# A change to a kernel

A Trainium2 kernel in raw Bass. Each change is traced through the code before it is run; then its result is given, and at the end why.

## The inputs

From the reference program:

~~~python
kernel_name = 'mk_perceiver_d1_seqx_r2_0c1513'
~~~

The reference program's inputs, by name, type and shape:

~~~text
x: float32 [16, 64, 512]
ctx_1024: float32 [16, 512, 512]
L0_xattn_Wq: float32 [512, 512]
L0_xattn_bq: float32 [512]
L0_xattn_Wk: float32 [512, 512]
L0_xattn_bk: float32 [512]
L0_xattn_Wv: float32 [512, 512]
L0_xattn_bv: float32 [512]
L0_xattn_Wo: float32 [512, 512]
L0_xattn_bo: float32 [512]
L0_attn_Wqkvg: float32 [2048, 512]
L0_attn_bqkvg: float32 [2048]
L0_attn_wave_frequency: float32 [16]
L0_attn_wave_damping: float32 [16]
L0_attn_wave_phase: float32 [16]
L0_attn_field_coupling: float32 [16, 16]
L0_attn_Wout: float32 [512, 512]
L0_attn_bout: float32 [512]
L0_ffn_W1: float32 [2048, 512]
L0_ffn_b1: float32 [2048]
L0_ffn_W2: float32 [512, 2048]
L0_ffn_b2: float32 [512]
~~~

## The kernel

This version passes the check below. Parts that the changes do not touch are left out, as marked.

~~~python
from contextlib import ExitStack
from concourse import bass, mybir
F32 = mybir.dt.float32
F32R = mybir.dt.float32r
I8 = mybir.dt.int8
ALU = mybir.AluOpType
ACT = mybir.ActivationFunctionType
AX = mybir.AxisListType
P = 128
B, T, D = 16, 64, 512
S = 512
SC = S // P
H = 16
HD = D // H
E8 = 8
G = 1024
FF = 2048
NT = B * T // P
DC = D // P
FC = FF // P
# ... lines 21 to 30 left out
NC = G // P
CT = NC + 1
def perceiver_kernel(nc, x, ctx, wq, wk, wv, woT, bo, wgT, bg, freq, damp, phase, coup, woutT, bout, w1T, w2T, b2,
                     small, out):
    st = ExitStack()
    with st:
        def sb(name, shape, dt=F32):
            return st.enter_context(nc.sbuf_tensor(name, shape, dt))
        def sem(name):
            return st.enter_context(nc.semaphore(name))
# ... lines 41 to 59 left out
        def f(ap):
            return ap.bitcast(F32)
# ... lines 62 to 69 left out
        lag_lo = sb("lag_lo", [P, T], F32R)
        lag_none = sb("lag_none", [P, T])
        rnorm = sb("rnorm", [P, H])
        mix_hi = sb("mix_hi", [P, P], F32R)
        mix_lo = sb("mix_lo", [P, P], F32R)
# ... lines 75 to 81 stand in the diff
        ln_ve = sb("ln_ve", [P, 3 * NT])
        ln_rs = sb("ln_rs", [P, 3 * NT])
        ln_nb = sb("ln_nb", [P, 3 * NT])
        neg_half = sb("neg_half", [P, 1])
        half_pi = sb("half_pi", [P, 1])
        b1c = sb("b1c", [P, FC])
        bqg = sb("bqg", [P, 2, DC])
# ... lines 89 to 97 left out
        wabs = sb("wabs", [P, 8])
        winv = sb("winv", [P, 4])
        (ctxr,), (wgraw,), (qfT, conv), (wst,) = region(
            [("ctxr", [P, 4, SC, D], F32)],
# ... lines 102 to 113 stand in the diff
             ("wv_hi", [P, DC, D], F32R), ("wv_lo", [P, DC, D], F32R)],
            [("toe_hi", [P, H, P], F32R), ("toe_lo", [P, H, P], F32R), ("woutraw", [P, DC, D], F32),
             ("bias_o", [P, D], F32)],
            [("wave_hi", [P, DC, B * T], F32R), ("wave_lo", [P, DC, B * T], F32R)])
        (m1_hi, m1_lo), (mt_hi, mt_lo), (wgq_hi, wgq_lo), (wout_hi, wout_lo) = region(
            [("m1_hi", [P, DC, D], F32R), ("m1_lo", [P, DC, D], F32R)],
            [("mt_hi", [P, 4, S], F32R), ("mt_lo", [P, 4, S], F32R)],
            [("wgq_hi", [P, DC, D], F32R), ("wgq_lo", [P, DC, D], F32R)],
            [("wout_hi", [P, DC, D], F32R), ("wout_lo", [P, DC, D], F32R)])
        (wkraw, wqraw), (qT,), (wgg_hi, wgg_lo) = region(
            [("wkraw", [P, DC, D], F32), ("wqraw", [P, DC, D], F32)],
            [("qT", [P, DC, B * T], F32)],
            [("wgg_hi", [P, DC, D], F32R), ("wgg_lo", [P, DC, D], F32R)])
        ((wvo_hi, wvo_lo, s_t, work, prob, at, amsb, amt_hi, amt_lo, qs),
         (k_raw, v_raw),
         (dep_hi, dep_lo, bkb, bvb),
# ... lines 130 to 137 stand in the diff
             ("bkb", [P, D], F32), ("bvb", [P, D], F32)],
            [("cvt_hi", [P, 2, D], F32R), ("cvt_lo", [P, 2, D], F32R), ("gate", [P, 2, D], F32),
             ("bias_2", [P, D], F32), ("w1s", [P, 2, DC, P], F32R), ("w2s", [P, 2, D], F32R),
             ("g32", [P, 2, D], F32), ("g_hi", [P, 2, D], F32R), ("g_lo", [P, 2, D], F32R)],
# ... lines 142 to 153 stand in the diff
        consts, par_in, tpos_ok = sem("consts"), sem("par_in"), sem("tpos_ok")
        ln_stats, ln_var, ln_rstd, ln_ready, xn_turned, xt_hi_ok, xt_lo_ok = map(sem, (
            "ln_stats", "ln_var", "ln_rstd", "ln_ready", "xn_turned", "xt_hi_ok", "xt_lo_ok"))
        m1_ps, m1_hi_ok, m1_lo_ok, wvo_ps, wvo_hi_ok, wvo_lo_ok = map(sem, (
            "m1_ps", "m1_hi_ok", "m1_lo_ok", "wvo_ps", "wvo_hi_ok", "wvo_lo_ok"))
        sums_ok, sumq_ok, qbias_ps, qbias_ok, u_ps, ctok_sum, ctok_ok, xbias_ps, xbias_ok, xres_ok = map(sem, (
            "sums_ok", "sumq_ok", "qbias_ps", "qbias_ok", "u_ps", "ctok_sum", "ctok_ok", "xbias_ps", "xbias_ok",
            "xres_ok"))
        abs_ok, abssum_ps, scale_ok, scaled_ok, tern_ok = map(sem, (
            "abs_ok", "abssum_ps", "scale_ok", "scaled_ok", "tern_ok"))
        q_ps, q_ok = sem("q_ps"), sem("q_ok")
        sp_u, lag_put, arg_ok, cos_ok, dec_ok, kern_ok, norm_ps, norm_ok = map(sem, (
# ... lines 166 to 177 stand in the diff
            "k_ps", "v_ps", "kb_ok", "kact_ok", "kfeat_ok", "vb_ok", "dep_ok", "dep_hi_ok", "dep_lo_ok"))
        wq_ps, qact_ok, qf_ok, wg_ps, gate_ok, qg_ok = map(sem, (
            "wq_ps", "qact_ok", "qf_ok", "wg_ps", "gate_ok", "qg_ok"))
        conv_odd_ok = sem("conv_odd_ok")
        toe_zero, toe_in, lag_ok, conv_ps, conv_ok, conv_turned, cvt_hi_ok, cvt_lo_ok, mixed, wave_ok, \
            wave_hi_ok, wave_lo_ok = map(sem, (
                "toe_zero", "toe_in", "lag_ok", "conv_ps", "conv_ok", "conv_turned", "cvt_hi_ok", "cvt_lo_ok",
                "mixed", "wave_ok", "wave_hi_ok", "wave_lo_ok"))
        wout_hi_ok, wout_lo_ok, bout_ok, out_ps, x2_ok, b2_ok = map(sem, (
            "wout_hi_ok", "wout_lo_ok", "bout_ok", "out_ps", "x2_ok", "b2_ok"))
        w1s_ok, w2s_ok, up_ps, gelu_ok, g_hi_ok, g_lo_ok, down_used, last_down, final_ok = map(sem, (
# ... lines 189 to 191 left out
        def rows(w):
            return w.rearrange("(c p) n -> p c n", p=P)
        def dep_view(buf, h):
            return buf[:, :, :].rearrange("p n (c h e) -> p n c h e", c=DC, h=H)[:, :, :, h, :]
        def token(t):
            return slice(t * P, t * P + P)
# ... lines 198 to 202 left out
            return n % DC, n // DC
        def q_bank(n):
# ... lines 205 to 210 stand in the diff
        def w_place(k, at):
            return at if k < 4 else at.rearrange("p (c n) -> p c n", c=4)
# ... lines 213 to 222 left out
        def ln2_xn(t):
            return xn[:, t % 2 if t >= 4 else 0, :]
        def piece(n):
            return n % DC, half(n // DC)
# ... lines 227 to 233 stand in the diff
        block = st.enter_context(nc.Block())
        @block.sync
        def _(sp):
            def first_loads(o):
                sp.dma_start(wqraw[:, o, :], rows(wq)[:, o, :]).then_inc(wqk_in[o], 16)
                sp.dma_start(wkraw[:, o, :], rows(wk)[:, o, :]).then_inc(wqk_in[o], 16)
                if o == 0:
                    sp.dma_start(cols[:, :, :], small[0]).then_inc(small_in, 16)
                    for n, a in enumerate((freq, damp, phase)):
                        sp.dma_start(wpar[:, n, :], a.partition_broadcast(P)).then_inc(par_in, 16)
                    sp.dma_start(cpl[0:H, :], coup).then_inc(par_in, 16)
                sp.dma_start(resid[:, 2 * o:2 * o + 2, :], x_v[:, 2 * o:2 * o + 2, :]).then_inc(x_in[o], 16)
            def abs_load(k):
                if k >= 3:
                    sp.wait_ge(abs_ok, k - 2)
                sp.dma_start(w_place(k, wab[:, k % 3, :]), w_chunk(k)).then_inc(wab_in[k % 3], 16)
            def ternary_load(k):
                sp.dma_start(w_place(k, wst[:, k % 4, :]), w_chunk(k)).then_inc(wst_in[k % 4], 16)
            for o in range(DC):
                first_loads(o)
            for k in range(3):
                abs_load(k)
# ... lines 256 to 274 stand in the diff
                    for m, part in enumerate((lag_hi, lag_lo)):
# ... lines 276 to 283 stand in the diff
            sp.dma_start(bvb[:, :], bg[1].partition_broadcast(P)).then_inc(kvb_in, 16)
            for k in range(2 * DC):
                if k < 4:
                    sp.wait_ge(wg_lo_ok[w_slot(k)], DC)
                else:
                    sp.wait_ge(tern_ok, k - 3)
                ternary_load(k)
            sp.wait_ge(v_ps, NT)
            sp.wait_ge(lag_put, 64)
# ... lines 293 to 306 left out
        def _(pool):
            steps = [0]
            def link(ins):
                steps[0] += 1
                ins.then_inc(pool_step, 1)
                pool.wait_ge(pool_step, steps[0])
            link(pool.memset(ident[:, :], 0.0))
            pool.affine_select(out=ident[:, :], in_=ident[:, :], compare_op=ALU.not_equal, fill=1.0, base=0,
                               pattern=[[-1, P]], channel_multiplier=1).then_inc(consts, 1)
            pool.memset(neg_half[:, :], -0.5).then_inc(consts, 1)
# ... lines 317 to 324 stand in the diff
            pool.wait_ge(tpos_ok, 2)
            pool.iota(tpos[:, NC:CT], pattern=[[1, 1]], base=T - 1, channel_multiplier=-1,
# ... lines 327 to 330 left out
            pool.tensor_scalar(tpos[:, :], tpos[:, :], 0.0, None, ALU.max).then_inc(tpos_ok, 1)
# ... lines 332 to 344 left out
            def attn_bias(t):
                if 0 <= t < NT:
                    pool.wait_ge(xbias_ok, 1)
                    pool.wait_ge(ln_ready, t + 1)
                    pool.tensor_tensor(resid[:, t, :], resid[:, t, :], xn[:, 1, :], ALU.add).then_inc(xres_ok, 1)
            def split_q(pair, b):
                if 0 <= pair < NT:
                    if pair:
                        pool.wait_ge(mt_used, 2 * DC * (pair - 1) + DC * (b + 1))
                    pool.wait_ge(q_ok, DC if pair < NT // 2 else 2 * DC)
                    src = qT[:, :, (2 * pair + b) * T:(2 * pair + b + 1) * T]
                    hi = qs[:, :, b, b * T:b * T + T]
                    lo = qs[:, :, b, (1 - b) * T:(1 - b) * T + T]
# ... lines 358 to 379 stand in the diff
            pool.wait_ge(k_ps, NT)
            pool.wait_ge(v_ps, NT)
            for m, buf in enumerate((toe_hi, toe_lo)):
                for q in range(2):
                    if m or q:
                        pool.wait_ge(toe_zero, 2 * m + q)
                    pool.memset(f(buf[q * T:q * T + T, :, q * T:q * T + T]), 0.0).then_inc(toe_zero, 1)
            pool.wait_ge(toe_zero, 4)
            pool.wait_ge(bout_in, 16)
            for t in range(NT):
                pool.tensor_tensor(resid[:, t, :], resid[:, t, :], bias_o[:, :], ALU.add).then_inc(bout_ok, 1)
# ... lines 391 to 416 left out
        def _(act):
# ... lines 418 to 466 left out
            abs_part(3)
            q_part(3)
# ... lines 469 to 475 stand in the diff
            abs_part(5)
            q_part(5)
# ... lines 478 to 480 left out
            def split_hi(n, hi, a, b):
                act.wait_ge(wg_in[n], 16)
                act.activation(hi[:, a:b, :], wgraw[:, w_slot(n), a:b, :], ACT.Copy).then_inc(wg_hi_ok[n], b - a)
            for i in range(NT + 1):
                def mt_hi_part(j):
                    g = 2 * DC * i + j
                    if i < NT:
                        act.wait_ge(ctx_turned, g + 1)
# ... lines 489 to 514 stand in the diff
                        if p:
                            act.wait_ge(exp_ok, p)
                            act.wait_ge(topk, 8 * p - 6)
                        to = slice(par * T, par * T + T)
                        act.activation(s_t[to, :], bank[2 + par][(1 - par) * T:(2 - par) * T, :],
                                       ACT.Copy).then_inc(cross_ok, 1)
                def keep_exp(p):
                    if 0 <= p < NT:
                        act.wait_ge(nmax_ok, p + 1)
# ... lines 524 to 539 stand in the diff
                            act.wait_ge(att_ps, p - (p == NT - 1))
# ... lines 541 to 559 stand in the diff
                if i == 2:
                    wvo_hi_part(3)
# ... lines 562 to 564 left out
                p = i - 4
                if 0 <= p < 4:
# ... lines 567 to 610 stand in the diff
            ln2_apply(7)
            xt_part(NT + 6, 6, ln2_bank(6))
            xt_part(NT + 7, 7, ln2_bank(7))
            def scale_part(k):
# ... lines 615 to 617 left out
                act.activation(v, v, ACT.Copy, scale=winv[:, 2 + k // 4:3 + k // 4]).then_inc(scaled_ok, 1)
            for t in range(NT):
# ... lines 620 to 624 left out
                act.activation(xn[:, t % 2, :], k_raw[:, t, :], ACT.Exp).then_inc(kact_ok, 1)
# ... lines 626 to 628 left out
                act.wait_ge(dep_ok, t + 1)
# ... lines 630 to 636 stand in the diff
                act.activation(qfT[:, c, tokens], bank[4 + n % 4][:, :], ACT.Relu, bias=bqg[:, 0, c:c + 1],
# ... lines 638 to 694 left out
        def _(dve):
# ... lines 696 to 771 left out
            for part in (PI_HI, PI_MID, PI_LO):
                link(dve.scalar_tensor_tensor(out=targ[:, :, :], in0=turns[:, :, :], scalar=-part,
                                              in1=targ[:, :, :], op0=ALU.mult, op1=ALU.add))
            absolute(targ[:, :, :], targ[:, :, :]).then_inc(arg_ok, 1)
            dve.wait_ge(cexp_ok, 1)
            link(dve.reciprocal(rinv[0:H, 0:1], rsum[0:H, :]))
# ... lines 778 to 784 stand in the diff
                dve.wait_ge(u_ps, 1)
# ... lines 786 to 789 left out
            def xbias_sum():
                dve.wait_ge(wo_in, 16)
# ... lines 792 to 854 left out
            def split_lo(n, lo, hi):
                for c in range(DC):
                    dve.wait_ge(wg_hi_ok[n], c + 1)
                    dve.tensor_tensor(lo[:, c, :], wgraw[:, w_slot(n), c, :], f(hi[:, c, :]),
                                      ALU.subtract).then_inc(wg_lo_ok[n], 1)
            def add_att(p):
                dve.wait_ge(xres_ok, p + 1)
                dve.wait_ge(att_ps, p + 1)
                dve.wait_ge(rinv_ok, p + 1)
                dve.scalar_tensor_tensor(out=resid[:, p, :], in0=att_bank(p)[:, :], scalar=rinv[:, p:p + 1],
                                         in1=resid[:, p, :], op0=ALU.mult, op1=ALU.add).then_inc(x1_ok, 1)
# ... lines 866 to 868 left out
            for i in range(NT + 1):
# ... lines 870 to 875 left out
                def top8(p, k):
                    if 0 <= p < NT:
# ... lines 878 to 884 left out
                        dve.match_replace(work[:, :], mx8[:, k, :], src[:, :], GONE).then_inc(topk, 1)
                def sum_rows(p, par):
                    if 0 <= p < NT:
                        rows64 = slice(par * T, par * T + T)
                        dve.wait_ge(cross_ok, 2 * p + 1 + par)
# ... lines 890 to 900 stand in the diff
                        dve.tensor_tensor(amt_part(p, 1), bank[7][:, :], f(amt_part(p, 0)),
                                          ALU.subtract).then_inc(amt_lo_ok, 1)
                mt_lo_part(0)
                if i == 1:
# ... lines 905 to 912 stand in the diff
                sum_rows(i - 1, 1)
                mt_lo_part(2)
                if 0 <= i - 1 < NT:
                    dve.wait_ge(scores_ok, 2 * i)
# ... lines 917 to 939 left out
                if i >= 3:
                    add_att(i - 3)
                p = i - 1
                if 0 <= p < NT:
                    dve.wait_ge(kept_ok, p + 1)
# ... lines 945 to 965 stand in the diff
            dve.wait_ge(att_ps, NT)
            def deposit(t):
                dve.wait_ge(dep_hi_ok, t + 1)
                dve.tensor_tensor(dep_lo[:, t, :], xn[:, t % 2, :], f(dep_hi[:, t, :]),
                                  ALU.subtract).then_inc(dep_lo_ok, 1)
            for t in range(NT):
                feat = xn[:, t % 2, :]
                dve.wait_ge(k_ps, t + 1)
                dve.tensor_tensor(k_raw[:, t, :], bank[2 * (t % 2)][:, :], bkb[:, :], ALU.add).then_inc(kb_ok, 1)
# ... lines 975 to 1063 left out
        def _(pe):
# ... lines 1065 to 1068 left out
            def turn(to, tile):
                for c in range(DC):
                    ins = pe.transpose(to[:, token(c)], tile[:, token(c)], ident[:, :])
                return ins
            def m1_step(o):
                pe.wait_ge(wqk_in[o], 32)
                for e in range(DC):
                    ins = pe.matmul(bank[e][:, :], wqraw[:, o, token(e)], wkraw[:, o, :], start=(o == 0),
                                    stop=(o == DC - 1))
                    if o == DC - 1:
                        ins.then_inc(m1_ps, 1)
            def turn_first(t):
                pe.wait_ge(ln_ready, t + 1)
                if t >= 4:
                    pe.wait_ge(xt_lo_ok, t - 1)
# ... lines 1084 to 1090 stand in the diff
            pe.wait_ge(sums_ok, DC)
            pe.wait_ge(xt_lo_ok, 1)
            for e in range(DC):
                pe.matmul(bank[4][:, e:e + 1], sum_k[:, token(e)], ones[:, :], start=True, stop=True)
            pe.matmul(bank[4][:, DC:DC + 1], bqk1[:, :].to_broadcast([P, P]), ones[:, :], start=True,
                      stop=True).then_inc(qbias_ps, 1)
            def q_product(n):
# ... lines 1098 to 1102 left out
                for e in range(DC):
                    if n == 0:
                        pe.wait_ge(m1_lo_ok, e + 1)
                    ins = three(q_bank(n)[:, :], m1_hi[:, e, token(d)], m1_lo[:, e, token(d)], xt_hi[:, e, half(h)],
# ... lines 1107 to 1140 left out
            def wvo_step(d, vs):
# ... lines 1142 to 1151 left out
                for v in vs:
                    ins = pe.matmul(wvo_bank(d)[:, :], wvraw[:, v, token(d)], woraw[:, v, :], start=(v == 0),
# ... lines 1154 to 1176 left out
            def k_product(t):
# ... lines 1178 to 1182 left out
                for d in range(DC):
                    if t == 0:
                        pe.wait_ge(wg_lo_ok[0], d + 1)
                    ins = three(bank[2 * (t % 2)][:, :], xt_hi[:, d, token(t)], xt_lo[:, d, token(t)], wk_hi[:, d, :],
                                wk_lo[:, d, :], d == 0, d == DC - 1)
                ins.then_inc(k_ps, 1)
            def v_product(t):
                if t >= 2:
                    pe.wait_ge(vb_ok, t - 1)
                if t == 0:
                    pe.wait_ge(x1_ok, NT - 1)
                for d in range(DC):
                    if t == 0:
                        pe.wait_ge(wg_lo_ok[1], d + 1)
                    ins = three(bank[2 * (t % 2) + 1][:, :], xt_hi[:, d, token(t)], xt_lo[:, d, token(t)],
                                wv_hi[:, d, :], wv_lo[:, d, :], d == 0, d == DC - 1)
                ins.then_inc(v_ps, 1)
            for i in range(NT + 1):
                def chunk(j):
# ... lines 1202 to 1208 stand in the diff
                        if g >= 4:
                            pe.wait_ge(mt_lo_ok, g - 3 if early else g - 1)
# ... lines 1211 to 1217 stand in the diff
                        pair, par, d = g // (2 * DC), g // DC % 2, g % DC
                        pe.wait_ge(mt_lo_ok, g + 1)
                        if d == 0:
                            pe.wait_ge(qs_ok, 4 * pair + 2 * par + 2)
                            if g == 0:
                                pe.wait_ge(q_ok, 2 * DC)
                            if pair:
                                pe.wait_ge(scores_ok, 2 * pair - 1 + par)
# ... lines 1226 to 1259 stand in the diff
                            pe.wait_ge(amt_lo_ok, pair + 1)
                            if pair == NT - 2:
                                pe.wait_ge(mt_lo_ok, 2 * DC * NT)
                            elif pair:
                                pe.wait_ge(x1_ok, min(pair, NT - 2))
                        for d in steps:
                            ins = three(att_bank(pair)[:, :], amt_part(pair, 0)[:, token(d)],
                                        amt_part(pair, 1)[:, token(d)], wvo_hi[:, d, :], wvo_lo[:, d, :], d == 0,
                                        d == DC - 1)
                        if steps[-1] == DC - 1:
                            ins.then_inc(att_ps, 1)
                def turn_prob(pair):
                    if 0 <= pair < NT:
                        pe.wait_ge(kept_ok, pair + 1)
# ... lines 1274 to 1280 stand in the diff
                g0 = 2 * DC * i
                ahead = 3 if i < 2 else 2
# ... lines 1283 to 1289 left out
                if i == 2:
                    turn_prob(0)
# ... lines 1292 to 1305 stand in the diff
                    continue
# ... lines 1307 to 1353 stand in the diff
            project(7, (0, 1, 2, 3))
            k_product(1)
# ... lines 1356 to 1364 left out
            def features(to, hi, lo, n):
                c, tokens = piece(n)
                for d in range(DC):
                    ins = three(to, hi[:, d, token(c)], lo[:, d, token(c)], xt_hi[:, d, tokens], xt_lo[:, d, tokens],
# ... lines 1369 to 1383 left out
            def wave_out(t):
# ... lines 1385 to 1391 left out
                for c in range(DC):
                    ins = three(bank[4 + t % 2][:, :], wave_hi[:, c, token(t)], wave_lo[:, c, token(t)],
# ... lines 1394 to 1404 left out
            for n in range(2 * DC + 1):
                if n < 2 * DC:
# ... lines 1407 to 1415 left out
                    for k in range(4):
                        ins = pe.transpose(bank[n % 2][:, token(k)], conv[:, 4 * h + k, token(c)], ident[:, :])
# ... lines 1418 to 1431 left out
            def down(n):
# ... lines 1433 to 1438 left out
                for k in range(4):
# ... lines 1440 to 1444 left out
                    ins = pe.matmul(to, g_hi[:, n % 2, token(k)], w2s[:, n % 2, :], start=False, stop=(c == FC - 1))
# ... lines 1446 to 1449 left out
            for n in range(2 * FC + 1):
                if n < 2 * FC:
# ... lines 1452 to 1455 left out
                    for d in range(DC):
                        pe.matmul(bank[n % 2][:, :], w1s[:, n % 2, d, :], xt_lo[:, d, half(n // FC)], start=(d == 0),
                                  stop=False)
                        ins = pe.matmul(bank[n % 2][:, :], w1s[:, n % 2, d, :], xt_hi[:, d, half(n // FC)],
# ... lines 1460 to 1465 left out
def kernel(x, ctx_1024, L0_xattn_Wq, L0_xattn_bq, L0_xattn_Wk, L0_xattn_bk, L0_xattn_Wv, L0_xattn_bv, L0_xattn_Wo,
# ... lines 1467 to 1494 left out
    ins = {}
    for name, v in arrays.items():
        arrays[name] = v = np.ascontiguousarray(v)
        ins[name] = nc.dram_tensor(name, v.shape, mybir.dt.from_np(v.dtype), kind="ExternalInput").ap()
    out = nc.dram_tensor("out", (B, T, D), F32, kind="ExternalOutput").ap()
    small = [ins.pop(n) for n in ("attn_bias_cols", "b1_cols", "wave_bias_cols")]
    perceiver_kernel(nc, small=small, out=out, **ins)
    r = run_bass_kernel_spmd(nc, [arrays], core_ids=[0])
    return r.results[0]["out"]
~~~

## The check

Each version is built for the chip and then run in the instruction-level simulator with its race detector on. The run must end, and the outputs must be finite and agree with the reference within bounds. A version can fail by a data race, a semaphore race, a deadlock, NaN or inf, wrong values, a read of memory that it has not written, or a refusal by the build. The simulator fills memory that was never written with NaN and refuses most reads of bytes that still belong to an earlier tile.

## Change 1, to the kernel above

~~~diff
--- before.py
+++ after.py
@@ -75,7 +75,6 @@
         ident = sb("ident", [P, P])
         ones = sb("ones", [P, 1])
         mask8 = sb("mask8", [P, E8])
-        fold = sb("fold", [P, T])
         xn = sb("xn", [P, 2, D])
         ln_s = sb("ln_s", [P, 3 * NT, 6])
         ln_mv = sb("ln_mv", [P, 3 * NT, 2])
@@ -102,12 +101,11 @@
             [("wgraw", [P, 4, DC, D], F32)],
             [("qfT", [P, DC, B * T], F32), ("conv", [P, NT, D], F32)],
             [("wst", [P, 4, FF], F32)])
-        (nat_hi, nat_lo), \
-            (early_hi, xn4, early_lo, xn2, targ, tdec, habs, cpr, wpar, wtmp, cpl, tpos), \
+        (ctx2,), \
+            (xn6, targ, tdec, habs, cpr, wpar, wtmp, cpl, tpos), \
             (wk_hi, wk_lo, wv_hi, wv_lo), (toe_hi, toe_lo, woutraw, bias_o), (wave_hi, wave_lo) = region(
-            [("nat_hi", [P, 2, SC, D], F32R), ("nat_lo", [P, 2, SC, D], F32R)],
-            [("early_hi", [P, SC, D], F32), ("xn4", [P, 4, D], F32), ("early_lo", [P, SC, D], F32),
-             ("xn2", [P, 2, D], F32), ("targ", [P, H, CT], F32), ("tdec", [P, H, CT], F32), ("habs", [P, H, NC], F32),
+            [("ctx2", [P, 4, SC, D], F32)],
+            [("xn6", [P, NT - 2, D], F32), ("targ", [P, H, CT], F32), ("tdec", [P, H, CT], F32), ("habs", [P, H, NC], F32),
              ("cpr", [P, P], F32), ("wpar", [P, 3, H], F32), ("wtmp", [P, 6, H], F32), ("cpl", [P, H], F32),
              ("tpos", [P, CT], F32)],
             [("wk_hi", [P, DC, D], F32R), ("wk_lo", [P, DC, D], F32R),
@@ -130,8 +128,8 @@
          (cvt_hi, cvt_lo, gate, bias_2, w1s, w2s, g32, g_hi, g_lo),
          (wab, turns, sum_k, sum_q, bias_x)) = region(
             [("wvo_hi", [P, DC, D], F32R), ("wvo_lo", [P, DC, D], F32R),
-             ("s_t", [P, S], F32), ("work", [P, S], F32), ("prob", [P, S], F32), ("at", [P, 2, SC, P], F32R),
-             ("amsb", [P, D], F32), ("amt_hi", [P, D], F32R), ("amt_lo", [P, D], F32R),
+             ("s_t", [P, S], F32), ("work", [P, S], F32), ("prob", [P, S], F32), ("at", [P, 2, SC, T], F32),
+             ("amsb", [P, 2, D], F32), ("amt_hi", [P, D], F32R), ("amt_lo", [P, D], F32R),
              ("qs", [P, DC, 2, P], F32R)],
             [("k_raw", [P, NT, D], F32), ("v_raw", [P, NT, D], F32)],
             [("dep_hi", [P, NT, D], F32R), ("dep_lo", [P, NT, D], F32R),
@@ -142,12 +140,12 @@
             [("wab", [P, 3, FF], F32), ("turns", [P, H, CT], F32), ("sum_k", [P, D], F32), ("sum_q", [P, D], F32),
              ("bias_x", [P, D], F32)])
         bank = [st.enter_context(nc.psum_tensor(f"bank{n}", [P, 512], F32)) for n in range(8)]
-        small_in, tab_in, bo_in, wo_in, wv_in = map(sem, ("small_in", "tab_in", "bo_in", "wo_in", "wv_in"))
+        small_in, bo_in, wo_in, wv_in = map(sem, ("small_in", "bo_in", "wo_in", "wv_in"))
         wst_in = [sem(f"wst_in{n}") for n in range(4)]
         wab_in = [sem(f"wab_in{n}") for n in range(3)]
         wqk_in = [sem(f"wqk_in{n}") for n in range(DC)]
         x_in = [sem(f"x_in{n}") for n in range(4)]
-        ctx_in = [sem(f"ctx_in{n}") for n in range(4)]
+        ctx_in = [sem(f"ctx_in{n}") for n in range(8)]
         kvb_in, wout_in, bout_in, b2_in, stored = map(sem, ("kvb_in", "wout_in", "bout_in", "b2_in", "stored"))
         wg_in = [sem(f"wg_in{n}") for n in range(4)]
         pool_step, dve_step = sem("pool_step"), sem("dve_step")
@@ -166,12 +164,11 @@
             "sp_u", "lag_put", "arg_ok", "cos_ok", "dec_ok", "kern_ok", "norm_ps", "norm_ok"))
         cmax_ok, cexp_ok, cpr_ok, coup_ps, mix_ok = map(sem, ("cmax_ok", "cexp_ok", "cpr_ok", "coup_ps", "mix_ok"))
         ctx_turned, mt_hi_ok, mt_lo_ok, mt_used = map(sem, ("ctx_turned", "mt_hi_ok", "mt_lo_ok", "mt_used"))
-        nat_hi_ok, nat_lo_ok, qs_ok, cross_ok, scores_ok = map(sem, (
-            "nat_hi_ok", "nat_lo_ok", "qs_ok", "cross_ok", "scores_ok"))
+        qs_ok, cross_ok, scores_ok = map(sem, ("qs_ok", "cross_ok", "scores_ok"))
         topk, nmax_ok, exp_ok, kept_ok, rinv_ok = map(sem, (
             "topk", "nmax_ok", "exp_ok", "kept_ok", "rinv_ok"))
-        prob_turned, at_hi_ok, at_lo_ok, am_ps, am_ok, amt_ps, amt_hi_ok, amt_lo_ok, att_ps, x1_ok = map(sem, (
-            "prob_turned", "at_hi_ok", "at_lo_ok", "am_ps", "am_ok", "amt_ps", "amt_hi_ok", "amt_lo_ok",
+        prob_turned, at_ok, am_ps, am_ok, amt_ps, amt_hi_ok, amt_lo_ok, att_ps, x1_ok = map(sem, (
+            "prob_turned", "at_ok", "am_ps", "am_ok", "amt_ps", "amt_hi_ok", "amt_lo_ok",
             "att_ps", "x1_ok"))
         wg_hi_ok, wg_lo_ok = ([sem(f"wg_{part}_ok{n}") for n in range(4)] for part in ("hi", "lo"))
         k_ps, v_ps, kb_ok, kact_ok, kfeat_ok, vb_ok, dep_ok, dep_hi_ok, dep_lo_ok = map(sem, (
@@ -205,6 +202,8 @@
             return bank[n % 4]
         def ctx_bank(g):
             return bank[(6, 7, 0, 1)[g % 4]] if g < 4 * DC else bank[g % 2]
+        def ctx_tile(b):
+            return (ctxr if b % 8 < 4 else ctx2)[:, b % 4, :, :]
         def w_chunk(k):
             q = k % 4
             return rows(w1T)[:, q, :] if k < 4 else rows(w2T)[:, 4 * q:4 * q + 4, :]
@@ -227,7 +226,7 @@
         def down_bank(t):
             return 4 + t if t < 4 else t - 2
         def first_xn(t):
-            return xn4[:, t, :] if t < 4 else xn2[:, t - 4, :] if t < 6 else xn[:, t - 6, :]
+            return xn6[:, t, :] if t < NT - 2 else xn[:, t - NT + 2, :]
         lags = nc.dram_tensor("lags", (2, H, 2 * T), F32, kind="Internal").ap()
         def wvo_bank(d):
             return bank[4 + d % 2]
@@ -256,19 +255,21 @@
             sp.dma_start(woraw[:, :, :], rows(woT)).then_inc(wo_in, 16)
             sp.dma_start(bias_x[:, :], bo.partition_broadcast(P)).then_inc(bo_in, 16)
             for b in range(B):
-                for c in range(SC):
-                    if b >= 4:
-                        sp.wait_ge(ctx_turned, DC * (b - 3))
-                        sp.wait_ge(nat_lo_ok, SC * (b - 4) + c + 1)
-                    sp.dma_start(ctxr[:, b % 4, c, :], rows(ctx[b])[:, c, :]).then_inc(ctx_in[b % 4], 16)
+                if b == 4:
+                    sp.wait_ge(ctok_ok, 1)
+                    sp.wait_ge(mix_ok, 1)
+                    sp.wait_ge(norm_ok, 1)
+                if b >= 8:
+                    sp.wait_ge(am_ps, b // 2 - 3)
+                sp.dma_start(ctx_tile(b), rows(ctx[b])).then_inc(ctx_in[b % 8], 16)
                 if b == 1:
                     for k in range(3, 2 * DC):
                         if k == 2 * DC - 2:
                             sp.dma_start(wvraw[:, :, :], rows(wv)).then_inc(wv_in, 16)
                         abs_load(k)
                 if b == 3:
-                    sp.dma_start(b1c[:, :], small[1]).then_inc(tab_in, 16)
-                    sp.dma_start(bqg[:, :, :], small[2]).then_inc(tab_in, 16)
+                    sp.dma_start(b1c[:, :], small[1]).then_inc(small_in, 16)
+                    sp.dma_start(bqg[:, :, :], small[2]).then_inc(small_in, 16)
                 if b == 4:
                     sp.wait_ge(lag_ok, 2)
                     sp.wait_ge(tpos_ok, 5)
@@ -276,8 +277,7 @@
                         sp.dma_start(lags[m, :, T:2 * T], lag_none[0:H, :]).then_inc(lag_put, 16)
                         sp.dma_start(lags[m, :, 0:T], f(part[0:H, :])).then_inc(lag_put, 16)
             for s, n in enumerate((2, 3, 0, 1)):
-                sp.wait_ge(ctx_turned, DC * (B - 3 + s))
-                sp.wait_ge(nat_lo_ok, SC * (B - 3 + s))
+                sp.wait_ge(am_ps, 5 + s // 2)
                 sp.dma_start(wgraw[:, s, :, :], rows(wgT[n])).then_inc(wg_in[n], 16)
             sp.wait_ge(att_ps, NT - 1)
             sp.dma_start(bkb[:, :], bg[0].partition_broadcast(P)).then_inc(kvb_in, 16)
@@ -317,8 +317,6 @@
             pool.memset(half_pi[:, :], TWO_PI / 4).then_inc(consts, 1)
             pool.memset(ones[:, :], 1.0).then_inc(consts, 1)
             pool.wait_ge(consts, 4)
-            pool.tensor_tensor(fold[:, :], ident[:, 0:T], ident[:, T:P], ALU.add).then_inc(consts, 1)
-            pool.wait_ge(consts, 5)
             pool.memset(lag_none[:, :], 0.0).then_inc(tpos_ok, 1)
             pool.iota(tpos[:, 0:NC], pattern=[[P, NC]], base=0, channel_multiplier=1,
                       allow_small_or_imprecise_dtypes=True).then_inc(tpos_ok, 1)
@@ -358,22 +356,12 @@
                     pool.tensor_scalar(hi, src, 1.0, 0.0, ALU.mult, ALU.add).then_inc(qs_ok, 1)
                     pool.wait_ge(qs_ok, 4 * pair + 2 * b + 1)
                     pool.tensor_tensor(lo, src, f(hi), ALU.subtract).then_inc(qs_ok, 1)
-            def nat_lo_part(pair, par):
-                if 0 <= pair < NT:
-                    b = 2 * pair + par
-                    for c in range(SC):
-                        pool.wait_ge(nat_hi_ok, SC * b + c + 1)
-                        pool.tensor_tensor(nat_lo[:, par, c, :], ctxr[:, b % 4, c, :], f(nat_hi[:, par, c, :]),
-                                           ALU.subtract).then_inc(nat_lo_ok, 1)
             split_q(0, 0)
             for i in range(NT + 1):
                 split_q(i, 1)
                 if 0 <= i - 4 < 4:
                     rstd(NT + i - 4)
-                if i != 1:
-                    nat_lo_part(max(i - 1, 0), 0)
                 split_q(i + 1, 0)
-                nat_lo_part(i - 1, 1)
                 attn_bias(i - 1)
             for t in range(4, NT):
                 rstd(NT + t)
@@ -469,7 +457,7 @@
             act.wait_ge(dec_ok, 1)
             act.activation(tdec[:, :, :], tdec[:, :, :], ACT.Exp, scale=-1.0).then_inc(cos_ok, 1)
             act.wait_ge(arg_ok, 1)
-            act.wait_ge(consts, 5)
+            act.wait_ge(consts, 4)
             act.activation(targ[:, :, :], targ[:, :, :], ACT.Sin, bias=half_pi[:, :], scale=-1.0).then_inc(cos_ok, 1)
             abs_part(4)
             q_part(4)
@@ -489,26 +477,12 @@
                         if g >= 4:
                             act.wait_ge(mt_used, g - 3)
                         act.activation(mt_hi[:, g % 4, :], ctx_bank(g)[:, :], ACT.Copy).then_inc(mt_hi_ok, 1)
-                def am_part(pair, par):
+                def am_part(pair):
                     if 0 <= pair < NT:
-                        b = 2 * pair + par
-                        act.wait_ge(am_ps, b + 1)
-                        if b:
-                            act.wait_ge(amt_ps, b)
-                        act.activation(amsb[:, :], bank[4 + par][:, :], ACT.Copy).then_inc(am_ok, 1)
-                def nat_hi_part(pair, par, cs):
-                    if 0 <= pair < NT:
-                        b = 2 * pair + par
-                        if cs[0] == 0:
-                            act.wait_ge(ctx_in[b % 4], 64 * (b // 4 + 1))
-                            if b >= 2:
-                                act.wait_ge(am_ps, b - 1)
-                            elif b == 1:
-                                act.wait_ge(ctok_ok, 1)
-                                act.wait_ge(mix_ok, 1)
-                                act.wait_ge(norm_ok, 1)
-                        for c in cs:
-                            act.activation(nat_hi[:, par, c, :], ctxr[:, b % 4, c, :], ACT.Copy).then_inc(nat_hi_ok, 1)
+                        act.wait_ge(am_ps, pair + 1)
+                        if pair >= 2:
+                            act.wait_ge(amt_ps, pair - 1)
+                        act.activation(amsb[:, pair % 2, :], bank[5][:, :], ACT.Copy).then_inc(am_ok, 1)
                 def cross(p, par):
                     if 0 <= p < NT:
                         act.wait_ge(mt_used, 2 * DC * p + DC * (par + 1))
@@ -524,16 +498,16 @@
                         if p:
                             act.wait_ge(prob_turned, p)
                         act.activation(prob[:, :], s_t[:, :], ACT.Exp, bias=nmax[:, :], scale=SCALE).then_inc(exp_ok, 1)
-                def at_hi_part(p):
+                def at_part(p):
                     if 0 <= p < NT:
                         act.wait_ge(prob_turned, p + 1)
                         if p:
-                            act.wait_ge(am_ps, 2 * p)
-                        act.activation(at[:, :, :, 0:T], bank[4][:, :].rearrange("p (c b n) -> p b c n", c=SC, b=2),
-                                       ACT.Copy).then_inc(at_hi_ok, 1)
+                            act.wait_ge(am_ps, p)
+                        act.activation(at[:, :, :, :], bank[4][:, :].rearrange("p (c b n) -> p b c n", c=SC, b=2),
+                                       ACT.Copy).then_inc(at_ok, 1)
                 def amt_hi_part(p):
                     if 0 <= p < NT:
-                        act.wait_ge(amt_ps, 2 * p + 2)
+                        act.wait_ge(amt_ps, p + 1)
                         if p == NT - 2:
                             act.wait_ge(mt_used, 2 * DC * NT)
                         elif p:
@@ -541,19 +515,14 @@
                         act.activation(amt_part(p, 0), bank[7][:, :], ACT.Copy).then_inc(amt_hi_ok, 1)
                 if i == NT:
                     cross(NT - 1, 1)
-                    nat_hi_part(NT - 1, 0, (0, 1))
-                    am_part(NT - 2, 0)
-                    nat_hi_part(NT - 1, 0, (2, 3))
-                    am_part(NT - 2, 1)
+                    am_part(NT - 2)
                     keep_exp(NT - 1)
                     amt_hi_part(NT - 2)
-                    nat_hi_part(NT - 1, 1, (0, 1))
-                    nat_hi_part(NT - 1, 1, (2, 3))
                     continue
                 mt_hi_part(0)
                 if i in (1, 2):
                     wvo_hi_part(2 * i - 2)
-                at_hi_part(i - 2)
+                at_part(i - 2)
                 mt_hi_part(1)
                 cross(i - 1, 1)
                 mt_hi_part(2)
@@ -567,44 +536,36 @@
                     if p:
                         act.wait_ge(xn_turned, NT + p)
                     ln_apply(NT + p, p, xn[:, 0, :])
-                if i != 1:
-                    nat_hi_part(max(i - 1, 0), 0, (0, 1))
                 keep_exp(i - 1)
                 mt_hi_part(4)
-                am_part(i - 2, 0)
-                if i != 1:
-                    nat_hi_part(max(i - 1, 0), 0, (2, 3))
+                am_part(i - 2)
                 mt_hi_part(5)
                 if i == 1:
                     wvo_hi_part(1)
-                nat_hi_part(i - 1, 1, (0, 1))
                 mt_hi_part(6)
-                am_part(i - 2, 1)
                 p = i - 4
                 if 0 <= p < 4:
                     xt_part(NT + p, p, bank[4])
                 mt_hi_part(7)
-                nat_hi_part(i - 1, 1, (2, 3))
                 amt_hi_part(i - 2)
                 if i == NT - 1:
-                    at_hi_part(NT - 2)
+                    at_part(NT - 2)
                 cross(i, 0)
             def ln2_apply(t):
                 act.wait_ge(xn_turned, NT + (4 if t < 6 else t - 1))
                 ln_apply(NT + t, t, ln2_xn(t))
-            at_hi_part(NT - 1)
-            act.wait_ge(mt_used, 4 * B)
-            split_hi(2, wgq_hi, 0, DC)
-            am_part(NT - 1, 0)
+            at_part(NT - 1)
             split_hi(0, wk_hi, 0, DC // 2)
-            am_part(NT - 1, 1)
             split_hi(0, wk_hi, DC // 2, DC)
+            am_part(NT - 1)
             amt_hi_part(NT - 1)
             ln2_apply(4)
             ln2_apply(5)
             split_hi(1, wv_hi, 0, DC)
             xt_part(NT + 4, 4, ln2_bank(4))
             xt_part(NT + 5, 5, ln2_bank(5))
+            act.wait_ge(mt_used, 4 * B)
+            split_hi(2, wgq_hi, 0, DC)
             ln2_apply(6)
             act.wait_ge(qs_ok, 4 * NT)
             split_hi(3, wgg_hi, 0, DC)
@@ -630,7 +591,7 @@
                 act.activation(dep_hi[:, t, :], xn[:, t % 2, :], ACT.Copy).then_inc(dep_hi_ok, 1)
             act.wait_ge(wg_lo_ok[2], DC)
             act.wait_ge(wg_lo_ok[3], DC)
-            act.wait_ge(tab_in, 32)
+            act.wait_ge(small_in, 48)
             for n in range(2 * DC):
                 c, tokens = piece(n)
                 act.wait_ge(wq_ps, n + 1)
@@ -778,7 +739,7 @@
             link(dve.tensor_scalar(cpl[0:H, :], cpl[0:H, :], rinv[0:H, 0:1], None, ALU.mult))
             dve.tensor_copy(cpr[0:H, :].rearrange("p (h e) -> p h e", e=E8),
                             cpl[0:H, :].unsqueeze(2).to_broadcast([H, H, E8])).then_inc(cpr_ok, 1)
-            dve.wait_ge(consts, 5)
+            dve.wait_ge(consts, 4)
             dve.tensor_reduce(mask8[:, :], ident[:, :].rearrange("p (h e) -> p e h", e=E8), AX.X,
                               ALU.add).then_inc(cpr_ok, 1)
             def token_part(t):
@@ -890,11 +851,6 @@
                         dve.scalar_tensor_tensor(out=s_t[rows64, :], in0=bank[2 + par][rows64, :],
                                                  scalar=ctok[rows64, p:p + 1], in1=s_t[rows64, :], op0=ALU.add,
                                                  op1=ALU.add).then_inc(scores_ok, 1)
-                def at_lo_part(p):
-                    if 0 <= p < NT:
-                        dve.wait_ge(at_hi_ok, p + 1)
-                        dve.tensor_tensor(at[:, :, :, T:P], bank[4][:, :].rearrange("p (c b n) -> p b c n", c=SC, b=2),
-                                          f(at[:, :, :, 0:T]), ALU.subtract).then_inc(at_lo_ok, 1)
                 def amt_lo_part(p):
                     if 0 <= p < NT:
                         dve.wait_ge(amt_hi_ok, p + 1)
@@ -905,8 +861,6 @@
                     scales()
                 if i in (1, 2):
                     wvo_lo_part(2 * i - 2)
-                if i < NT:
-                    at_lo_part(i - 2)
                 mt_lo_part(1)
                 if 0 <= i - 4 < 4:
                     ln2_stats(i - 4)
@@ -945,21 +899,19 @@
                     dve.reciprocal(rinv[:, p:p + 1], rsum[:, :]).then_inc(rinv_ok, 1)
                 if i < NT:
                     amt_lo_part(i - 2)
-                if i == NT - 1:
-                    at_lo_part(NT - 2)
                 sum_rows(i, 0)
-            at_lo_part(NT - 1)
             ln2_stats(4)
             ln2_stats(5)
-            split_lo(2, wgq_lo, wgq_hi)
-            dve.wait_ge(am_ps, B)
+            dve.wait_ge(am_ps, NT - 1)
             split_lo(0, wk_lo, wk_hi)
+            add_att(6)
             amt_lo_part(NT - 1)
-            add_att(6)
             ln2_stats(6)
             xt_lo_part(NT + 4, 4, ln2_bank(4))
             xt_lo_part(NT + 5, 5, ln2_bank(5))
+            dve.wait_ge(am_ps, NT)
             split_lo(1, wv_lo, wv_hi)
+            split_lo(2, wgq_lo, wgq_hi)
             add_att(7)
             ln2_stats(7)
             dve.wait_ge(kvb_in, 32)
@@ -1084,7 +1036,7 @@
                 turn(turn_bank(t), first_xn(t)).then_inc(xn_turned, 1)
             for o in range(DC - 1):
                 m1_step(o)
-            pe.wait_ge(consts, 5)
+            pe.wait_ge(consts, 4)
             for t in range(4):
                 turn_first(t)
             m1_step(DC - 1)
@@ -1202,7 +1154,7 @@
                     if i < NT:
                         b, d, g = 2 * i + j // DC, j % DC, 2 * DC * i + j
                         if d == 0:
-                            pe.wait_ge(ctx_in[b % 4], 64 * (b // 4 + 1))
+                            pe.wait_ge(ctx_in[b % 8], 16 * (b // 8 + 1))
                         early = g < 4 * DC
                         if g < 2:
                             pe.wait_ge(xbias_ok if g else mix_ok, 1)
@@ -1211,7 +1163,7 @@
                         elif g >= 2:
                             pe.wait_ge(q_ok, g + 3)
                         for c in range(SC):
-                            ins = pe.transpose(ctx_bank(g)[:, token(c)], ctxr[:, b % 4, c, token(d)], ident[:, :])
+                            ins = pe.transpose(ctx_bank(g)[:, token(c)], ctx_tile(b)[:, c, token(d)], ident[:, :])
                         ins.then_inc(ctx_turned, 1)
                 def score(g):
                     if 0 <= g < 2 * DC * NT:
@@ -1226,34 +1178,26 @@
                         pe.matmul(bank[2 + par][:, :], qs[:, d, par, :], mt_lo[:, g % 4, :], start=(d == 0), stop=False)
                         pe.matmul(bank[2 + par][:, :], qs[:, d, par, :], mt_hi[:, g % 4, :], start=False,
                                   stop=(d == DC - 1)).then_inc(mt_used, 1)
-                def weigh(pair, par, part):
+                def weigh(pair, cs):
                     if 0 <= pair < NT:
-                        b = 2 * pair + par
-                        if part == 0:
-                            pe.wait_ge(at_lo_ok, pair + 1)
-                            if b == 1:
+                        if cs[0] == 0:
+                            pe.wait_ge(at_ok, pair + 1)
+                            if pair == 0:
                                 pe.wait_ge(wvo_lo_ok, DC)
-                            if b >= 2:
-                                pe.wait_ge(am_ok, b - 1)
-                        pe.wait_ge(nat_lo_ok, SC * b + 2 * part + 2)
-                        for c in (2 * part, 2 * part + 1):
-                            pe.matmul(bank[4 + par][:, :], at[:, par, c, :], nat_lo[:, par, c, :], start=(c == 0),
-                                      stop=False)
-                            ins = pe.matmul(bank[4 + par][:, :], at[:, par, c, :], nat_hi[:, par, c, :], start=False,
-                                            stop=(c == SC - 1))
-                        if part:
+                            else:
+                                pe.wait_ge(am_ok, pair)
+                        for c in cs:
+                            for par in range(2):
+                                ins = pe.matmul(bank[5][par * T:par * T + T, :], at[:, par, c, :],
+                                                ctx_tile(2 * pair + par)[:, c, :], start=(c == 0), stop=(c == SC - 1))
+                        if cs[-1] == SC - 1:
                             ins.then_inc(am_ps, 1)
-                def join(pair, par):
+                def join(pair):
                     if 0 <= pair < NT:
-                        b = 2 * pair + par
-                        pe.wait_ge(am_ok, b + 1)
-                        if par == 0 and pair:
+                        pe.wait_ge(am_ok, pair + 1)
+                        if pair:
                             pe.wait_ge(amt_lo_ok, pair)
-                        for d in range(DC):
-                            at0 = d * P + T * par
-                            ins = pe.matmul(bank[7][:, at0:at0 + T], amsb[:, token(d)], fold[:, :], start=True,
-                                            stop=True)
-                        ins.then_inc(amt_ps, 1)
+                        turn(bank[7], amsb[:, pair % 2, :]).then_inc(amt_ps, 1)
                 def project(pair, steps):
                     if 0 <= pair < NT:
                         if steps[0] == 0:
@@ -1274,7 +1218,7 @@
                         if pair == 0:
                             pe.wait_ge(wvo_lo_ok, 3)
                         if pair >= 1:
-                            pe.wait_ge(am_ok, 2 * pair - 1)
+                            pe.wait_ge(at_ok, pair)
                         if pair >= 3:
                             pe.wait_ge(xt_lo_ok, NT + min(pair - 2, 4))
                         turn(bank[4], prob).then_inc(prob_turned, 1)
@@ -1292,14 +1236,9 @@
                 wvo_in_turn(i, 1)
                 project(i - 3, (0,))
                 if i == NT:
-                    weigh(i - 2, 0, 0)
-                    weigh(i - 2, 0, 1)
-                    weigh(i - 2, 1, 0)
-                    weigh(i - 2, 1, 1)
-                    project(i - 3, (1,))
-                    join(i - 2, 0)
-                    join(i - 2, 1)
-                    project(i - 3, (2, 3))
+                    weigh(i - 2, (0, 1, 2, 3))
+                    project(i - 3, (1, 2, 3))
+                    join(i - 2)
                     project(i - 2, (0, 1))
                     turn_prob(i - 1)
                     project(i - 2, (2, 3))
@@ -1307,47 +1246,47 @@
                 chunk(2)
                 score(g0 + 2 - ahead)
                 wvo_in_turn(i, 2)
-                weigh(i - 2, 0, 0)
+                if i != 2:
+                    weigh(i - 2, (0, 1))
                 chunk(3)
                 score(g0 + 3 - ahead)
                 wvo_in_turn(i, 3)
-                weigh(i - 2, 0, 1)
+                weigh(i - 2, (0, 1) if i == 2 else (2, 3))
                 chunk(4)
                 score(g0 + 4 - ahead)
+                if i == 2:
+                    weigh(i - 2, (2, 3))
                 wvo_in_turn(i, 4)
-                weigh(i - 2, 1, 0)
                 project(i - 3, (1,))
                 chunk(5)
                 score(g0 + 5 - ahead)
                 wvo_in_turn(i, 5)
-                weigh(i - 2, 1, 1)
-                join(i - 2, 0)
+                project(i - 3, (2,))
                 if 0 <= i - 4 < 4:
                     pe.wait_ge(ln_ready, NT + i - 4 + 1)
-                    pe.wait_ge(am_ok, 2 * (i - 2) + 1)
+                    pe.wait_ge(at_ok, i - 1)
                     turn(bank[4], xn[:, 0, :]).then_inc(xn_turned, 1)
                 chunk(6)
                 score(g0 + 6 - ahead)
                 wvo_in_turn(i, 6)
-                project(i - 3, (2, 3))
+                project(i - 3, (3,))
                 chunk(7)
                 score(g0 + 7 - ahead)
                 wvo_in_turn(i, 7)
-                join(i - 2, 1)
+                join(i - 2)
                 if i != 1:
                     turn_prob(i - 1)
             def ln2_turn(t):
                 pe.wait_ge(ln_ready, NT + t + 1)
-                if t < 6:
-                    pe.wait_ge(am_ok, B - 5 + t)
+                if t == 4:
+                    pe.wait_ge(at_ok, NT)
+                elif t == 5:
+                    pe.wait_ge(am_ok, NT)
                 else:
                     pe.wait_ge(xt_lo_ok, NT + t - 1)
                 turn(ln2_bank(t), ln2_xn(t)).then_inc(xn_turned, 1)
-            for par in range(2):
-                weigh(7, par, 0)
-                weigh(7, par, 1)
-            join(7, 0)
-            join(7, 1)
+            weigh(7, (0, 1, 2, 3))
+            join(7)
             k_product(0)
             ln2_turn(4)
             ln2_turn(5)
~~~

### Trace

1. The hunks in order.
 - `fold` is removed.
 - The region `nat_hi/nat_lo` against `early_hi, xn4, ...` becomes `ctx2` against `xn6, targ, ...`.
 - `at` becomes F32 `[P,2,SC,T]`; `amsb` becomes `[P,2,D]`.
 - `tab_in`, `nat_*_ok` and `at_hi_ok/at_lo_ok` go; `at_ok` is new; `ctx_in` has 8 entries.
 - `ctx_tile` and `first_xn` are changed.
 - SP: one DMA per ctx tile, new waits at b == 4 and b >= 8, `b1c/bqg` on `small_in`, wgraw gated by `am_ps`.
 - Pool: the fold add and `nat_lo_part` are removed.
 - ACT: consts 4, `am_part` per pair, `at_part`, a reordered tail.
 - DVE: `at_lo_part` is removed, the tail reordered.
 - PE: `weigh` in fp32 into bank 5, `join` as transposes into bank 7, new bank 4 waits, moved projects.

2. Space. `ctx2` is 4·4·512·4 = 32768 bytes; the nat pair was 2·16384, the same. The `xn6` alternative is 12288 plus about 2.9 KB. In the other region `at` falls 4096 to 2048 and `amsb` rises 2048 to 4096, so `amt_hi` (28672) and `qs` (32768) keep their offsets. Semaphores: minus tab_in, two nat and one at, plus four ctx_in, net 0. No growth.

3. Does the DMA of ctx 4 and 5 destroy live data? Tile 4 covers bytes 0..8191, which is xn6[0..3]; tile 5 covers 8192..16383: xn6[4..5], targ, tdec, habs, cpr, wpar, wtmp, cpl, tpos. SP waits `ctok_ok`, `mix_ok`, `norm_ok` before tile 4, and `lag_ok 2`, `tpos_ok 5` between tiles 4 and 5. `ctok` covers all token tiles, so its PE product would follow their transposes; `cpr` feeds mix; targ and tdec feed norm and lag. The producers stand in omitted lines. The old ACT overwrote xn4 after the same three waits.

4. Can SP block its own producers there? Before b == 4 it has issued wq, wk, x, wo, bo, wv, all abs loads, b1c and bqg. The old ACT reached the same three waits at i = 1, before mt_hi 14, when PE needed only ctx 0..3. The new wait needs nothing from tile 4. No cycle.

5. Ring of 8. b=8 waits am_ps 1 (pair 0, tiles 0 and 1); b=9 waits 1; b=10 waits 2; b=15 waits 4 (pair 3, tiles 6 and 7). Transposes of those tiles are earlier on PE, and the Trainium skill's TensorE page says matmuls complete in program order. PE waits 16 for b 0..7 and 32 for 8..15, one DMA each. The wgraw slots 0,1 hold tiles 8,9 (am_ps 5) and slots 2,3 hold 10,11 (am_ps 6): `5 + s // 2`. Right.

6. wk/wv over ctx2. wk_hi lies on tile 12 and wk_lo on 13 (pair 6); wv_hi on 14 and wv_lo on 15 (pair 7). ACT's `at_part(7)` waits am_ps 7 before wk_hi; DVE waits `NT - 1` before wk_lo. `am_part(7)` waits am_ps 8 before wv_hi; DVE waits NT before wv_lo. All four are closed.

7. Is `weigh` legal and right? Both operands are F32 in SBUF, K = 128, M = 64, N = 512, and the output starts at partition 0 or 64. at[s, par, c, n] comes from bank 4 column c·128 + b·64 + n, matching prob row b·64+n; ctx_tile row c·128+p matches `rows`. Two open accumulation groups share bank 5, each with start at c = 0. Does the second start clear the first? The Trainium skill's PSUM page says the zero region is the bank times the quadrants written; par 0 has quadrants 0,1 and par 1 has 2,3, so they are independent.

8. `join`: the transpose of amsb chunk c gives bank7[d, c·128 + par·64 + t], the column layout of the old `at0 = d*P + T*par`. It waits am_ok pair+1, and amt_lo_ok pair for bank 7. Before writing amsb slot pair%2, ACT waits amt_ps pair-1, which is join(pair-2). Good.

9. Bank 5: weigh(p) waits am_ok p. Bank 4: turn_prob(p) waits at_ok p; the LN turn in trip i waits at_ok i-1, the read of pair i-2; turn_prob from pair 3 also waits xt_lo_ok. DVE no longer reads prob from bank 4. The single `at` buffer: at_part(p) waits am_ps p. Trip 7 runs at_part(5), then at_part(6) waits am_ps 6, given by weigh(5) in that trip. Trip 8 weighs pair 6 with at_ok 7. The tail has ln2_turn(4) wait at_ok 8 (bank 4) and ln2_turn(5) wait am_ok 8 (bank 5), fitting the old par 0 and par 1 waits.

10. First trip of weigh, i = 2. It waits `wvo_lo_ok, DC` after `wvo_in_turn(2, 3)` and before chunk(4); formerly that wait came after chunk(4) and wvo_in_turn(2, 4). If PE's last wvo step were in turn 4, or DVE's wvo_lo_part(3) stood after mt_lo_part(4), this would hang. ACT has wvo_hi_part(3) before mt_hi_part(4), and four steps per d would fit turns 0..3. The deciding lines of `wvo_in_turn` and the DVE loop are left out. The hunk's special case `i != 2` delays weigh by exactly one turn. The question stays open, with no printed cycle.

11. ACT am_part(i-2) stands after mt_hi_part(4). The second weigh half is issued before chunk(5) in trip 2 and earlier otherwise, so no wait on chunk(5) arises. Project(i-3) ends after chunk 6, before join, as it did; amt_hi_part then waits att_ps, which is met.

12. Tail deadlock? PE: weigh 7, join 7, k_product(0) needs wg_lo_ok[0]. ACT gives hi[0] after at_part(7); DVE gives lo[0] after am_ps 7; neither needs PE beyond weigh 7. DVE add_att(6) needs att_ps 7, issued in trip 8. amt_lo_part(7) then feeds project(7). split_hi(2) follows xt_part(13), which needs ln2_turn(5), itself before project(7). DVE split_lo(2) then follows, and add_att(7) after it. SP's ternary loads wait longer on wg_lo_ok[2], but bkb and bvb are already issued. No printed cycle. wgq over mt still waits mt_used 64.

13. Consts: affine, neg_half, half_pi and ones make 4, matching every printed wait.

14. `small_in`: cols gives 16, b1c and bqg bring it to 48. A wait for 16 elsewhere could be met by partial increments of b1c if it were not ordered before that DMA. SP issues b1c after abs_load(7), hence abs_ok 5, and ACT's q_part(3) precedes abs_part(4). That part follows PE's qbias product, the likely consumer of cols. The waiters are in omitted lines. The final wait of 48 needs all three DMAs.

15. Weighing. Printed reuse distances, banks and counts all close. The riskiest access is the DMA of tiles 4 and 5 over xn6 and the wave scratch, closed by the ctok, mix, norm and lag waits. What remains is a possible hang at weigh(0) and a possible semaphore race on small_in, neither shown by printed lines. The forecast is a pass.

Verdict before the run: it passes the check (chance of passing: 73 in 100).

### Result

The version passed the check. It also gave the right result on a Trainium2 chip.

## Why change 1 passed

A near version failed with a data race:

~~~text
RaceCondition: Single-core race (core 0)
READ(bias_x) without proper synchronization with prior op WRITE(qs) which is Pool instruction #33, but this READ is only synchronized with Pool instructions through #32.
Prior Instruction I-229 :  PL TensorScalarPtr wait:S[q_ok]>=4 out=[dt.float32r@qs_set:[[1024, 128], [256, 4], [1, 64]]] in=[dt.float32@qT_set:[[4096, 128], [1024, 4], [1, 64]], 1, 0] op0=AluOpType.mult reverse0=False op1=AluOpType.add reverse1=False apply_transpose=False is_tensor_scalar_addr=False is_scalar_tensor_tensor=False is_tensor_tensor_scan=False negate_second_output=False  update:S[qs_ok]++1
[cut]
~~~

From that version to this one:

~~~diff
--- before.py
+++ after.py
@@ -130,5 +130,5 @@
             [("wvo_hi", [P, DC, D], F32R), ("wvo_lo", [P, DC, D], F32R),
              ("s_t", [P, S], F32), ("work", [P, S], F32), ("prob", [P, S], F32), ("at", [P, 2, SC, T], F32),
-             ("amsb", [P, D], F32), ("amt_hi", [P, D], F32R), ("amt_lo", [P, D], F32R),
+             ("amsb", [P, 2, D], F32), ("amt_hi", [P, D], F32R), ("amt_lo", [P, D], F32R),
              ("qs", [P, DC, 2, P], F32R)],
             [("k_raw", [P, NT, D], F32), ("v_raw", [P, NT, D], F32)],
@@ -481,7 +481,7 @@
                     if 0 <= pair < NT:
                         act.wait_ge(am_ps, pair + 1)
-                        if pair:
-                            act.wait_ge(amt_ps, pair)
-                        act.activation(amsb[:, :], bank[5][:, :], ACT.Copy).then_inc(am_ok, 1)
+                        if pair >= 2:
+                            act.wait_ge(amt_ps, pair - 1)
+                        act.activation(amsb[:, pair % 2, :], bank[5][:, :], ACT.Copy).then_inc(am_ok, 1)
                 def cross(p, par):
                     if 0 <= p < NT:
@@ -1198,5 +1198,5 @@
                         if pair:
                             pe.wait_ge(amt_lo_ok, pair)
-                        turn(bank[7], amsb).then_inc(amt_ps, 1)
+                        turn(bank[7], amsb[:, pair % 2, :]).then_inc(amt_ps, 1)
                 def project(pair, steps):
                     if 0 <= pair < NT:
@@ -1247,11 +1247,14 @@
                 score(g0 + 2 - ahead)
                 wvo_in_turn(i, 2)
-                weigh(i - 2, (0, 1))
+                if i != 2:
+                    weigh(i - 2, (0, 1))
                 chunk(3)
                 score(g0 + 3 - ahead)
                 wvo_in_turn(i, 3)
-                weigh(i - 2, (2, 3))
+                weigh(i - 2, (0, 1) if i == 2 else (2, 3))
                 chunk(4)
                 score(g0 + 4 - ahead)
+                if i == 2:
+                    weigh(i - 2, (2, 3))
                 wvo_in_turn(i, 4)
                 project(i - 3, (1,))
~~~

The place most likely to break was the layout behind `qs`. If `region` lays each alternative out in order from one base (its body is left out), `wab` takes 24576 bytes and `turns` 576, so `bias_x` covers 29248 to 31295.

In the near version `at` had already shrunk to 2048 bytes while `("amsb", [P, D], F32)` stayed at 2048. That put `qs` at 30720, inside `bias_x`. The message names this pair: `READ(bias_x)` against `WRITE(qs)`, whose write waits only `q_ok` >= 4. `split_q(0, 0)` has no wait on the `bias_x` reader; `xbias_ok` is waited for later, in `attn_bias`.

In this version `("amsb", [P, 2, D], F32)` gives back the 2048 bytes. `qs` starts at 32768, as before the change, past the end of `bias_x`. `amt_hi` and `amt_lo` still cover `bias_x`, but their first writes follow the joins, after chunk 1, which waits `xbias_ok`.

The rule comes from the code and the message: when buffers of two alternatives share bytes, a write to one must be ordered with the accesses to the other, here by a wait. Doubling `amsb` also lets ACT wait `amt_ps` pair-1, with slot `pair % 2`. The race text does not concern that wait.

The trace in hindsight. Step 2 decided it: `at` 4096 to 2048, `amsb` 2048 to 4096, so `amt_hi` stays at 28672 and `qs` at 32768; the recount agrees. It did not set these offsets against the alternative holding `wab` and `bias_x`, so the margin of 1472 bytes went unnamed, and step 15 ranked the DMA over `xn6` as riskiest instead. One clause is false: step 11 says that project(i-3) ended before join "as it did", but in the old code `join(i - 2, 0)` came before `project(i - 3, (2, 3))` and only `join(i - 2, 1)` after it; this did not bear on the verdict. Steps 3, 10 and 14 rested on left-out lines, and step 14 guessed the consumer of `cols`. The pass settles step 10's possible hang at the first `weigh`, and for this build the checker found no semaphore race on `small_in`.

To carry over. When a buffer inside an overlaid region changes size, recompute the byte range of every later buffer of that alternative and compare it with the other alternatives' live ranges, since a shrink can slide an early-written buffer onto data still to be read.
